# A change to a kernel

A Trainium2 kernel in raw Bass. Each change is traced through the code before it is run; then its result is given, and at the end why.

## The inputs

From the reference program:

~~~python
kernel_name = 'mk_perceiver_d1_seqx_r8_d3f6a2'
~~~

The reference program's inputs, by name, type and shape:

~~~text
x: float32 [1, 128, 512]
ctx_4096: float32 [1, 2048, 512]
mask_BxSxS2_ff0: float32 [1, 128, 2048]
L0_xattn_wq: float32 [512, 4096]
L0_xattn_wk: float32 [512, 1024]
L0_xattn_wv: float32 [512, 1024]
L0_xattn_wo: float32 [4096, 512]
L0_attn_in_proj_w: float32 [18560, 512]
L0_attn_conv_w: float32 [10240, 1, 4]
L0_attn_conv_b: float32 [10240]
L0_attn_dt_bias: float32 [128]
L0_attn_A_log: float32 [128]
L0_attn_D: float32 [128]
L0_attn_norm_weight: float32 [8192]
L0_attn_out_proj_w: float32 [512, 8192]
L0_ffn_weight_quantized: int32 [131072]
L0_ffn_weight_scales: float32 [512, 32]
L0_ffn_weight_zero_points: int32 [512, 32]
L0_ffn_bias: float32 [512]
~~~

## The kernel

This version passes the check below. Parts that the changes do not touch are left out, as marked.

~~~python
from contextlib import ExitStack
import numpy as np
import concourse.bass as bass
from concourse import mybir
F32 = mybir.dt.float32
F32R = mybir.dt.float32r
F16 = mybir.dt.float16
I32 = mybir.dt.int32
ALU = mybir.AluOpType
ACT = mybir.ActivationFunctionType
X_AXIS = mybir.AxisListType.X
P = 128
DM = 512
KC = DM // P
SK = 2048
KB = SK // 512
KT = SK // P
G = 8
HG = 4
# ... lines 20 to 31 left out
PAIRS = (slice(0, KC // 2), slice(KC // 2, KC))
HALF_STEPS = KT // 2
# ... lines 34 to 37 left out
SUM_STEPS = (1, 3)
LAST_SPREAD = 12
VALUE_TURN = 9
def at_least(eng, sem, count):
    if not isinstance(count, int) or count > 0:
        eng.wait_ge(sem, count)
def keep_wait_apart(eng):
    eng.nop(nofuse=True)
def build(nc, x, mask, ctx_t, rope_k_cos, rope_k_sin, rope_q_cos, rope_q_sin, wk, wv, wq, wo, w_dt, w_bc,
          w_hs, w_gate, w_out, conv_w, conv_b, dt_bias, a_log, d_skip, norm_w, q_packed, q_scale, q_zero,
          q_bias, out):
    with ExitStack() as whole:
        def sb(name, shape, dt=F32, scope=whole):
            return scope.enter_context(nc.sbuf_tensor(name, shape, dt))
        xres = sb("xres", [P, DM])
        for_q = ExitStack()
        qx_lo = sb("qx_lo", [P, KC, P], F32R, for_q)
        qx_hi = sb("qx_hi", [P, KC, P], F32R, for_q)
        for_q.close()
        xn = sb("xn", [P, DM])
        bias_bc = sb("bias_bc", [P, DM])
        xnT = sb("xnT", [P, KC, P])
        ident = sb("ident", [P, P])
        ones = sb("ones", [P, P])
        ones_r = sb("ones_r", [P, P], F32R)
        ident_r = sb("ident_r", [P, P], F32R)
        stats = sb("stats", [P, 2, 6])
        mean_var = sb("mean_var", [P, 2])
        var_eps = sb("var_eps", [P, 1])
        rstd = sb("rstd", [P, 1])
        half_neg = sb("half_neg", [P, 1])
# ... lines 69 to 74 stand in the diff
        v_lo = sb("v_lo", [P, KT, DH], F32R, attn)
        cos_k = sb("cos_k", [P, SK], F32, attn)
        sin_k = sb("sin_k", [P, SK], F32, attn)
        under_mask = ExitStack()
        high_23 = sb("high_23", [P, 2, SK], F16, under_mask)
        under_mask.close()
        mask_sb = sb("mask_sb", [P, SK], F32, attn)
        under_parts = ExitStack()
        high_01 = sb("high_01", [P, 2, SK], F16, under_parts)
        under_parts.close()
        pt_hi_01 = sb("pt_hi_01", [P, 2, 512], F32R, attn)
        pt_lo_01 = sb("pt_lo_01", [P, 2, 512], F32R, attn)
        third = ExitStack()
# ... lines 88 to 91 left out
        third.close()
        to_turn = ExitStack()
        rope_a_r = sb("rope_a_r", [P, 2, 512], F32R, to_turn)
        rope_b_r = sb("rope_b_r", [P, 2, 512], F32R, to_turn)
        to_turn.close()
# ... lines 97 to 100 left out
        wqo_hi = sb("wqo_hi", [P, KC, 512], F32R, attn)
        under_weights = ExitStack()
        pt_hi_third = sb("pt_hi_third", [P, 512], F32R, under_weights)
        under_weights.close()
        wk_hi = sb("wk_hi", [P, KC, DH], F32R, attn)
        wv_hi = sb("wv_hi", [P, KC, DH], F32R, attn)
        arriving = ExitStack()
        wk_raw = sb("wk_raw", [P, KC, DH], F32, arriving)
        wv_raw = sb("wv_raw", [P, KC, DH], F32, arriving)
        wqo_raw = sb("wqo_raw", [P, KC, 512], F32, arriving)
        arriving.close()
        under_weights = ExitStack()
        pt_lo_third = sb("pt_lo_third", [P, 512], F32R, under_weights)
        under_weights.close()
        wk_lo = sb("wk_lo", [P, KC, DH], F32R, attn)
        wv_lo = sb("wv_lo", [P, KC, DH], F32R, attn)
        wqo_lo = sb("wqo_lo", [P, KC, 512], F32R, attn)
        pt_hi = [pt_hi_01[:, 0, :], pt_hi_01[:, 1, :], pt_hi_third[:, :]]
        pt_lo = [pt_lo_01[:, 0, :], pt_lo_01[:, 1, :], pt_lo_third[:, :]]
# ... lines 120 to 128 left out
        stage = ExitStack()
        ctx_raw = sb("ctx_raw", [P, KB, KC, 512], F32, stage)
        stage.close()
        output = ExitStack()
        attn_hi = sb("attn_hi", [P, HG, P], F32R, output)
        attn_lo = sb("attn_lo", [P, HG, P], F32R, output)
        output.close()
        turned = ExitStack()
        probs_r = sb("probs_r", [P, HG, SK], F32R, turned)
        turned.close()
        in_halves = ExitStack()
        halves = sb("halves", [P, HG, 2, SK], F16, in_halves)
        in_halves.close()
        probs = sb("probs", [P, HG, SK], F32, attn)
        attn.close()
        mam = ExitStack()
        arriving = ExitStack()
        w_gate_sb = sb("w_gate_sb", [P, 2, KC, 512], F32, arriving)
        arriving.close()
# ... lines 148 to 160 left out
        early = ExitStack()
        digits = sb("digits", [P, KC, DM // 2, 2], I32, early)
        early.close()
        early = ExitStack()
        levels = sb("levels", [P, KC, DM], F32, early)
        early.close()
        wT = sb("wT", [P, KC, DM], F32, mam)
        second_bc = ExitStack()
        w_bc_sb = sb("w_bc_sb", [P, 2, KC, 512], F32, second_bc)
        second_bc.close()
        w_out_lo = sb("w_out_lo", [P, 2, KC, 512], F32R, mam)
        weights = sb("weights", [P, KC, DM], F32, mam)
        last_y = ExitStack()
        y_last_hi = sb("y_last_hi", [P, 4, P], F32R, last_y)
        y_last_lo = sb("y_last_lo", [P, 4, P], F32R, last_y)
        last_y.close()
# ... lines 177 to 180 left out
        pre = ExitStack()
        bc_acc = sb("bc_acc", [P, 4 * BCC, P], F32, pre)
        bc_act = sb("bc_act", [P, 4 * BCC, P], F32, pre)
        pre.close()
# ... lines 185 to 194 left out
        to_turn = ExitStack()
        y_r = sb("y_r", [P, 2, 512], F32R, to_turn)
        to_turn.close()
        y = sb("y", [P, 2, 512], F32, mam)
        conv = sb("conv", [P, 2, 4, P], F32, mam)
        to_turn = ExitStack()
        hsT_r = sb("hsT_r", [P, 2, 4, P], F32R, to_turn)
        to_turn.close()
# ... lines 203 to 209 left out
        mam.close()
# ... lines 211 to 237 left out
        names = """consts_ready rounded_ready mask_in bias_in wk_in wv_in
            wq_in wo_in out_stored xres_half_added norm_stats norm_agg norm_eps norm_rstd xn_ready xnT_mm xnT_ready
            qx_hi_ready qx_lo_ready first_wq_hi first_wq_lo wq_hi_ready wq_lo_ready wo_hi_ready wo_lo_ready
            attn_hi_ready attn_lo_ready ctx_hi_ready ctx_lo_ready wk_hi_ready wk_lo_ready wv_hi_ready wv_lo_ready
            kproj_ready krope_mul krope_add k_hi_ready k_lo_ready qproj_ready qrope_mul qrope_add qT_mm qT_hi_ready
            qT_lo_ready vproj_ready v_copied vT_mm v_hi_ready v_lo_ready scores_ready scores_masked neg_max_ready
            probs_ready high_half_ready low_half_ready pv_step pT_mm pt_hi_ready pt_lo_ready pv_ready inv_sum_ready inv_hi_ready inv_lo_ready diag_ready
# ... lines 245 to 255 left out
        turned_high = [whole.enter_context(nc.semaphore(f"turned_high{i}")) for i in range(2)]
        turned_low = [whole.enter_context(nc.semaphore(f"turned_low{i}")) for i in range(2)]
# ... lines 258 to 262 left out
        def _(sp):
# ... lines 264 to 271 left out
            for i, two in enumerate(PAIRS):
                sp.dma_start(ctx_raw[:, 0, two, :], ctx_t[:, two, 0:512]).then_inc(first_ctx_in[i], 16)
            sp.dma_start(wqo_raw[:, :, :], wq[0]).then_inc(s["wq_in"], 16)
# ... lines 275 to 285 left out
            sp.wait_ge(s["qproj_ready"], 1)
            sp.dma_start(wqo_raw[:, :, :], wq[1]).then_inc(s["wq_in"], 16)
            sp.wait_ge(s["kproj_ready"], KB)
# ... lines 289 to 291 left out
            def turn_low(g, h):
                sp.wait_ge(s["low_half_ready"], HG * g + h + 1)
                keep_wait_apart(sp)
                sp.dma_start_transpose(halves[:, h, 1, :].rearrange("p (t q) -> p t q", q=P), halves[:, h, 0, :])\
                    .then_inc(turned_low[h % 2], 16)
            def turn_high(g, h):
                sp.wait_ge(turned_low[h % 2], 32 * g + 16 * (h // 2 + 1))
                keep_wait_apart(sp)
                sp.dma_start_transpose(halves[:, h, 0, :].rearrange("p (t q) -> p t q", q=P), high_half[h])\
                    .then_inc(turned_high[h // 2], 16)
            def reload_mask(g):
# ... lines 303 to 310 stand in the diff
                turn_high(g, 1)
            def turn_last_heads(g):
                turn_low(g, 2)
                turn_low(g, 3)
                turn_high(g, 2)
                turn_high(g, 3)
            with sp.Fori(2, G) as g:
                turn_first_heads(g - 2)
                turn_last_heads(g - 2)
                reload_mask(g - 2)
                sp.wait_ge(s["pv_step"], KT * (g - 1) - 1)
# ... lines 322 to 325 left out
                sp.dma_start(wqo_raw[:, :, :], wq[g]).then_inc(s["wq_in"], 16)
            turn_first_heads(G - 2)
            turn_last_heads(G - 2)
            reload_mask(G - 2)
            sp.wait_ge(s["oproj_ready"], HG * (G - 1))
            sp.dma_start(wqo_raw[:, :, :], wo[G - 1]).then_inc(s["wo_in"], 16)
# ... lines 332 to 334 left out
            sp.wait_ge(s["vproj_ready"], KB * G)
# ... lines 336 to 351 left out
            sp.wait_ge(s["scores_ready"], HG * KB * G)
# ... lines 353 to 390 left out
            for i, cols in enumerate(HALVES):
# ... lines 392 to 395 left out
        def _(pe):
# ... lines 397 to 400 left out
            def turn_identity(count, spare):
                for _ in range(count):
# ... lines 403 to 414 left out
            def project_k_block(g, b):
# ... lines 416 to 425 left out
                last.then_inc(s["kproj_ready"], 1)
            def project_q(g):
                if first_head(g):
                    pe.wait_ge(s["qx_lo_ready"], 1)
                for c in range(KC):
                    if first_head(g) and c == 0:
                        pe.wait_ge(s["first_wq_lo"], 1)
                    elif first_head(g) and c == 2:
                        pe.wait_ge(s["wq_lo_ready"], 1)
                    elif not first_head(g) and c % 2 == 0:
                        pe.wait_ge(s["wq_lo_ready"], 2 * g + c // 2)
                    last = pairs(oq_bank[:, :], qx_hi[:, c, :], qx_lo[:, c, :], wqo_hi[:, c, :], wqo_lo[:, c, :],
                                 c == 0, c == KC - 1)
                last.then_inc(s["qproj_ready"], 1)
# ... lines 440 to 486 left out
            def scores(g):
                pe.wait_ge(s["qT_lo_ready"], g + 1)
                for h in range(HG):
                    for b in range(KB):
                        j = KB * h + b
                        if h == 0:
                            if b in (0, KB - 1):
                                pe.wait_ge(s["xres_ready"], HG * g + 16 - HG + b // 3 + 1)
                            pe.wait_ge(s["k_lo_ready"], KB * g + b + 1)
# ... lines 496 to 498 left out
                        pairs(ring_a[b][:, :], qT_hi[:, h, :], qT_lo[:, h, :], k_hi[:, b * 512:(b + 1) * 512],
                              k_lo[:, b * 512:(b + 1) * 512], True, True).then_inc(s["scores_ready"], 1)
                    if h == 0:
                        transpose_v_block(g, KB - 1)
            def spread_inverse_sums(hi, lo):
                pe.matmul(oq_bank[:, :].rearrange("p (h t) -> p h t", h=HG), ones_r[:, :], hi, start=True, stop=False)
                pe.matmul(oq_bank[:, :].rearrange("p (h t) -> p h t", h=HG), ones_r[:, :], lo, start=False, stop=True)\
                    .then_inc(s["bcast_mm"], 1)
            def values(g, u):
                pair, step = u // HALF_STEPS, u % HALF_STEPS
                pe.wait_ge(s["pt_hi_ready"], KT * g + u + 1)
                pe.wait_ge(s["pt_lo_ready"], KT * g + u + 1)
                for j in range(2):
                    tile, cols = 2 * step + j, HALVES[j]
                    last = pairs(out_pair_bank[pair][:, 0:DM // 2], v_hi[:, tile, :], v_lo[:, tile, :],
                                 pt_hi[u % 3][:, cols], pt_lo[u % 3][:, cols], tile == 0, tile == KT - 1)
                last.then_inc(s["pv_step"], 1)
            def attend(g):
                project_v_block(g + 1, 1)
                project_v_block(g + 1, 2)
                for u in range(KT):
                    if u == HALF_STEPS:
                        pe.wait_ge(s["inverse_ready"], g + 1)
                    values(g, u)
                    if u == VALUE_TURN:
                        transpose_v_block(g + 1, 0)
                    if u == VALUE_TURN + 3:
                        transpose_v_block(g + 1, 1)
                project_v_block(g + 1, 3)
            def last_transpose(u):
                pair, tile = u // HALF_STEPS, 2 * (u % HALF_STEPS)
                if u == 0:
                    pe.wait_ge(s["probs_ready"], HG * (G - 1) + 2)
                    pe.wait_ge(s["v_lo_ready"], KB * G)
                elif u == HALF_STEPS:
                    pe.wait_ge(s["probs_ready"], HG * G - 1)
                    pe.wait_ge(s["last_exp"], KB)
                if u >= 2:
                    pe.wait_ge(s["pt_lo_ready"], KT * (G - 1) + u - 1)
                for j in range(4):
                    last = pe.transpose(ring_b[(u + 1) % 2][:, j * P:(j + 1) * P].bitcast(F32R),
                                        probs_r[:, 2 * pair + j % 2, (tile + j // 2) * P:(tile + j // 2 + 1) * P],
                                        ident_r[:, :])
                last.then_inc(s["pT_mm"], 1)
            def last_values(u):
                pair, step = u // HALF_STEPS, u % HALF_STEPS
                pe.wait_ge(s["pt_lo_ready"], KT * (G - 1) + u + 1)
                for j in range(2):
                    tile, cols = 2 * step + j, HALVES[j]
                    last = pairs(last_pv_bank[pair][:, 0:DM // 2], v_hi[:, tile, :], v_lo[:, tile, :],
                                 last_pt_hi[u % 3][:, cols], last_pt_lo[u % 3][:, cols], tile == 0,
                                 tile == KT - 1)
                if step == HALF_STEPS - 1:
                    last.then_inc(s["pv_ready"], 1)
            def last_project_out(pair, half):
                dst, cols = (oq_bank, bank[0])[half], HALVES[half]
                pe.wait_ge(s["attn_lo_ready"], 2 * (G - 1) + pair + 1)
                for h in (2 * pair, 2 * pair + 1):
                    last = pairs(dst[:, 0:DM // 2], attn_hi[:, h, :], attn_lo[:, h, :], wqo_hi[:, h, cols],
                                 wqo_lo[:, h, cols], h == 0, h == HG - 1)
                if pair == 1:
                    last.then_inc(s["half_mm"], 1)
            def attend_last():
                for u in range(KT):
                    if u == 2:
                        pe.wait_ge(s["scores_masked"], HG * KB * G - KB + 1)
# ... lines 565 to 572 left out
                last_values(KT - 2)
                pe.wait_ge(s["wo_lo_ready"], G)
                last_project_out(0, 0)
                last_values(KT - 1)
# ... lines 577 to 580 left out
            def project_out(g):
                pe.wait_ge(s["wo_lo_ready"], g + 1)
                pe.wait_ge(s["inverse_ready"], g + 1)
                for h in range(HG):
                    pe.wait_ge(s["attn_lo_ready"], 2 * g + h // 2 + 1)
                    pairs(head_out_bank[h][:, :], attn_hi[:, h, :], attn_lo[:, h, :], wqo_hi[:, h, :],
                          wqo_lo[:, h, :], True, True).then_inc(s["oproj_ready"], 1)
# ... lines 588 to 604 left out
            with pe.Fori(0, G - 1) as g:
# ... lines 606 to 610 left out
            scores(G - 1)
# ... lines 612 to 648 left out
            def last_out(i, half):
                n = CH // 2 - 1
                hi, lo = ((y_gT_hi, y_gT_lo), (y_last_hi, y_last_lo))[i]
# ... lines 652 to 655 left out
                for t in range(4):
                    pe.wait_ge(s["ygT_lo_ready"], 4 * (2 * n + i) + t + 1)
                    last = pairs(dst[:, 0:DM // 2], hi[:, t, :], lo[:, t, :], w_out_hi[:, i, t, cols],
# ... lines 659 to 739 left out
            for g in range(G):
# ... lines 741 to 758 left out
            pe.wait_ge(s["weights_ready"], 2)
            for c in range(KC):
                transpose_weights(c)
            transpose_norm(3)
            for dst, cols in zip((bank[5], bank[0]), HALVES):
                for c in range(KC):
                    pe.wait_ge(s["xnT_ready"], 2 + c // 2)
                    pe.wait_ge(s["wT_ready"], c + 1)
                    last = pe.matmul(dst[:, 0:DM // 2], xnT[:, c, :], wT[:, c, cols], start=c == 0, stop=c == KC - 1)
                last.then_inc(s["ffn_mm"], 1)
        @block.scalar
        def _(act):
# ... lines 771 to 779 stand in the diff
                               out_pair_bank[pair][:, 0:DM // 2], ACT.Copy).then_inc(s["attn_hi_ready"], 1)
            def q_high(g):
                act.wait_ge(s["qT_mm"], g + 1)
                act.activation(qT_hi[:, :, :].rearrange("p h t -> p (h t)"), ring_b[0][:, :], ACT.Copy)\
                    .then_inc(s["qT_hi_ready"], 1)
            def k_high(g, b):
                act.wait_ge(s["krope_add"], KB * g + b + 1)
                act.activation(k_hi[:, b * 512:(b + 1) * 512], rope_a[:, (b + 1) % 2, :], ACT.Copy)\
# ... lines 788 to 794 stand in the diff
                for h in range(HG):
                    act.wait_ge(s["neg_max_ready"], HG * g + h + 1)
                    act.activation(probs[:, h, :], probs[:, h, :], ACT.Exp, bias=neg_max[:, h:h + 1],
                                   accum_out=row_sum[:, h:h + 1]).then_inc(s["probs_ready"], 1)
                    act.wait_ge(s["probs_ready"], HG * g + h + 1)
                    if h == 2:
                        act.wait_ge(s["scores_masked"], HG * KB * (g + 1))
                    act.activation(high_half[h], probs[:, h, :], ACT.Copy, scale=HALF_SCALE)\
                        .then_inc(s["high_half_ready"], 1)
            def turned_high_parts(g):
                for u in range(KT):
                    pair, step = u // HALF_STEPS, u % HALF_STEPS
                    if step == 0:
                        act.wait_ge(turned_high[pair], 32 * (g + 1))
                    if u == 2:
                        act.wait_ge(s["kproj_ready"], KB * (g + 2))
                    if u >= 3:
                        act.wait_ge(s["pv_step"], KT * g + u - 2)
                    act.activation(pt_hi[u % 3].rearrange("p (t h q) -> p t h q", t=2, h=2),
                                   halves[:, 2 * pair:2 * pair + 2, 0, 2 * step * P:2 * (step + 1) * P]
                                   .rearrange("p h (t q) -> p t h q", t=2), ACT.Copy).then_inc(s["pt_hi_ready"], 1)
                    if u == SUM_STEPS[1]:
                        act.wait_ge(s["inv_sum_ready"], g + 1)
# ... lines 818 to 823 stand in the diff
                    if u == 7:
                        k_high(g + 1, 3)
                    if u == HALF_STEPS:
                        v_copy(g + 1, 1)
                    if u == HALF_STEPS + 2:
                        attn_high(g, 0)
                    if u == VALUE_TURN + 3:
                        v_high(g + 1, 0)
            def v_copy(g, b):
                act.wait_ge(s["vproj_ready"], KB * g + b + 1)
                act.wait_ge(s["krope_add"], KB * g + (KB - 1 if b == 0 else KB))
                if b >= 2:
                    act.wait_ge(s["vT_mm"], KB * g + b - 1)
                act.activation(rope_b[:, (b + 1) % 2, :], v_bank[b][:, :], ACT.Copy).then_inc(s["v_copied"], 1)
            def v_high(g, b):
                act.wait_ge(s["vT_mm"], KB * g + b + 1)
                act.activation(v_hi[:, 4 * b:4 * b + 4, :].rearrange("p t d -> p (t d)"), ring_b[b % 2][:, :],
                               ACT.Copy).then_inc(s["v_hi_ready"], 1)
# ... lines 842 to 853 left out
            def last_exps():
                for h in range(HG - 1):
                    act.wait_ge(s["neg_max_ready"], HG * (G - 1) + h + 1)
                    act.activation(probs[:, h, :], probs[:, h, :], ACT.Exp, bias=neg_max[:, h:h + 1],
                                   accum_out=row_sum[:, h:h + 1]).then_inc(s["probs_ready"], 1)
            def last_attn_high(pair):
                act.wait_ge(s["attn_out_ready"], pair + 1)
                act.activation(attn_hi[:, 2 * pair:2 * pair + 2, :].rearrange("p h t -> p (h t)"),
                               probs[:, 1, 256 * pair:256 * (pair + 1)], ACT.Copy).then_inc(s["attn_hi_ready"], 1)
            def last_pt_high():
                for u in range(KT):
                    if u == 2:
                        act.wait_ge(s["k_lo_ready"], KB * G)
                    if u % 2 == 1 and u // 2 < KB:
                        if u == 1:
                            act.wait_ge(s["neg_max_ready"], HG * G)
                        last_exp_block(u // 2)
                    act.wait_ge(s["pT_mm"], u + 1)
                    act.activation(last_pt_hi[u % 3], ring_b[(u + 1) % 2][:, :], ACT.Copy).then_inc(s["pt_hi_ready"], 1)
                    if u == LAST_SPREAD:
                        act.wait_ge(s["bcast_mm"], 1)
                        act.activation(probs[:, 2, 0:512], oq_bank[:, :], ACT.Copy).then_inc(s["bcast_ready"], 1)
                    if u == KT - 2:
                        last_attn_high(0)
            def ctx_high(b, pieces=slice(0, KC)):
                act.activation(ctx_hi[:, pieces, b * 512:(b + 1) * 512], ctx_raw[:, b, pieces, :], ACT.Copy)\
                    .then_inc(s["ctx_hi_ready"], 1)
            act.wait_ge(first_ctx_in[0], 16)
            ctx_high(0, PAIRS[0])
            act.wait_ge(s["xnT_mm"], 1)
            act.activation(qx_hi[:, :, :].rearrange("p c t -> p (c t)"), oq_bank[:, :], ACT.Copy)\
                .then_inc(s["qx_hi_ready"], 1)
            act.wait_ge(first_ctx_in[1], 16)
            ctx_high(0, PAIRS[1])
            act.wait_ge(s["wq_in"], 16)
            for two, done in zip(PAIRS, (s["first_wq_hi"], s["wq_hi_ready"])):
                act.activation(wqo_hi[:, two, :], wqo_raw[:, two, :], ACT.Copy).then_inc(done, 1)
            act.wait_ge(ctx_in[1], 16)
            ctx_high(1, PAIRS[0])
            ctx_high(1, PAIRS[1])
            def first_v_copy(b):
                act.wait_ge(s["vproj_ready"], b + 1)
                act.wait_ge(s["ctx_lo_ready"], 2 * b + 2)
                act.activation(first_v[b], first_v_bank[b][:, :], ACT.Copy).then_inc(s["v_copied"], 1)
            act.wait_ge(ctx_in[2], 16)
            ctx_high(2, PAIRS[0])
            ctx_high(2, PAIRS[1])
# ... lines 901 to 914 left out
            act.activation(rope_b[:, 0, :], first_v_bank[KB - 1][:, :], ACT.Copy).then_inc(s["v_copied"], 1)
            v_high(0, 2)
            with act.Fori(0, G - 1) as g:
# ... lines 918 to 923 left out
            v_high(G - 1, KB - 1)
# ... lines 925 to 928 left out
            act.activation(xnT[:, :, :].rearrange("p c t -> p (c t)"), oq_bank[:, :], ACT.Copy)\
                .then_inc(s["xnT_ready"], 1)
            act.wait_ge(s["xnT_ready"], 1)
            act.activation(xnT_hi[:, :, :], xnT[:, :, :], ACT.Copy).then_inc(s["xnT_hi_ready"], 1)
            act.wait_ge(s["small_in"], 112)
            act.activation(alog_bc[:, :], alog_bc[:, :], ACT.Exp).then_inc(s["neg_a"], 1)
            act.activation(same_step_bank[:, :].rearrange("p (h l) -> p h l", h=4),
                           ident[:, :].unsqueeze(1).broadcast_to([P, 4, P]), ACT.Copy).then_inc(s["same_step_ready"], 1)
# ... lines 937 to 940 left out
            for i in range(BCC):
# ... lines 942 to 950 left out
                if i == 2:
                    act.wait_ge(gate_in[0], 32)
                    act.activation(w_gate_hi[:, :, :], w_gate_sb[:, 0, :, :], ACT.Copy)\
# ... lines 954 to 959 left out
            def gate_high(n, i):
                act.wait_ge(gate_in[i], 16 * n + 32)
                act.activation(w_gate_hi[:, :, :], w_gate_sb[:, i, :, :], ACT.Copy).then_inc(s["gate_hi_ready"], 1)
            def out_high(n, i):
# ... lines 964 to 968 left out
                act.activation(w_out_hi[:, i, :, :], w_out_sb[:, i, :, :], ACT.Copy).then_inc(s["wout_hi_ready"], 1)
# ... lines 970 to 1026 left out
            act.activation(squares[:, :], hs_bank(0, 1)[:, :], ACT.Copy).then_inc(s["second_hs_copied"], 1)
# ... lines 1028 to 1036 left out
            def wT_copy(c):
                act.wait_ge(s["wT_mm"], c + 1)
                act.activation(wT[:, c, :], bank[1 + c][:, :], ACT.Copy).then_inc(s["wT_ready"], 1)
            for c in range(KC - 1):
                wT_copy(c)
            for half, cols in enumerate(HALVES):
                act.wait_ge(s["xnT_mm"], 3 + half)
                act.activation(xnT[:, PAIRS[half], :].rearrange("p c t -> p (c t)"),
                               (oq_bank, bank[6])[half][:, cols], ACT.Copy).then_inc(s["xnT_ready"], 1)
            wT_copy(KC - 1)
        @block.vector
        def _(dve):
# ... lines 1049 to 1052 left out
            def layer_norm(n, meanwhile=None):
# ... lines 1054 to 1058 left out
                dve.tensor_scalar(xn[:, :], xres[:, :], mean_var[:, 0:1], rstd[:, 0:1], ALU.subtract, ALU.mult)\
                    .then_inc(s["xn_ready"], 1)
            def k_rotate_part(g, b, part):
                blk, slot = slice(b * 512, (b + 1) * 512), (b + 1) % 2
                if part == 0:
                    dve.tensor_tensor(rope_a[:, slot, :], ring_a[b][:, :], cos_k[:, blk], ALU.mult)
                elif part == 1:
                    dve.tensor_tensor(rope_b[0:64, slot, :], ring_a[b][64:128, :], sin_k[64:128, blk], ALU.mult)
                elif part == 2:
                    dve.tensor_tensor(rope_b[64:128, slot, :], ring_a[b][0:64, :], sin_k[0:64, blk], ALU.mult)\
                        .then_inc(s["krope_mul"], 1)
                else:
                    dve.wait_ge(s["krope_mul"], KB * g + b + 1)
                    dve.tensor_tensor(rope_a[:, slot, :], rope_a[:, slot, :], rope_b[:, slot, :], ALU.add)\
                        .then_inc(s["krope_add"], 1)
            def k_rotate(g, b):
                dve.wait_ge(s["kproj_ready"], KB * g + b + 1)
                if b == 0 and not (isinstance(g, int) and g == 0):
                    dve.wait_ge(s["k_lo_ready"], KB * g)
                    dve.wait_ge(s["vT_mm"], KB * g)
                if b == 1:
                    dve.wait_ge(s["qT_mm"], g + 1)
                if b >= 2:
                    dve.wait_ge(s["k_lo_ready"], KB * g + b - 1)
                for part in range(4):
                    k_rotate_part(g, b, part)
            def q_rotate(g):
                dve.wait_ge(s["qproj_ready"], g + 1)
                q = oq_bank[:, :].rearrange("p (h two d) -> p h two d", h=HG, two=2)
                qb = rope_b[:, 0, :].rearrange("p (h two d) -> p h two d", h=HG, two=2)
# ... lines 1089 to 1097 left out
            def q_low(g):
                dve.wait_ge(s["qT_hi_ready"], g + 1)
                dve.tensor_tensor(qT_lo[:, :, :].rearrange("p h t -> p (h t)"), ring_b[0][:, :],
                                  qT_hi[:, :, :].rearrange("p h t -> p (h t)").bitcast(F32), ALU.subtract)\
                    .then_inc(s["qT_lo_ready"], 1)
            def low_half(g, h):
                dve.wait_ge(s["high_half_ready"], HG * g + h + 1)
                dve.scalar_tensor_tensor(halves[:, h, 0, :], probs[:, h, :], HALF_SCALE, high_half[h], ALU.mult,
                                         ALU.subtract).then_inc(s["low_half_ready"], 1)
            def q_and_k(g):
                low_half(g - 1, 0)
                low_half(g - 1, 1)
                k_rotate(g, 0)
# ... lines 1111 to 1113 left out
                k_rotate(g, 1)
            def v_low(g, b):
                dve.wait_ge(s["v_hi_ready"], KB * g + b + 1)
                dve.tensor_tensor(v_lo[:, 4 * b:4 * b + 4, :].rearrange("p t d -> p (t d)"), ring_b[b % 2][:, :],
                                  v_hi[:, 4 * b:4 * b + 4, :].rearrange("p t d -> p (t d)").bitcast(F32),
                                  ALU.subtract).then_inc(s["v_lo_ready"], 1)
# ... lines 1120 to 1123 left out
            def mask_scores(g):
                for h in range(HG):
                    for b in range(KB):
                        dve.wait_ge(s["mask_in"], 16 * (g + 1))
                        dve.wait_ge(s["scores_ready"], HG * KB * g + KB * h + b + 1)
                        keep_wait_apart(dve)
# ... lines 1130 to 1135 left out
                    if h == 0:
                        v_low(g, KB - 1)
                row_max(g, HG - 1)
            first_three, fourth = slice(0, HG - 1), slice(HG - 1, HG)
            def last_invert(heads, count):
                dve.reciprocal(inv_sum[:, heads], row_sum[:, heads]).then_inc(s["inv_sum_ready"], 1)
                dve.wait_ge(s["inv_sum_ready"], count)
            def last_split_inverse(heads, count):
                dve.tensor_scalar(inv_hi[:, heads], inv_sum[:, heads], 1.0, None, ALU.mult)\
                    .then_inc(s["inv_hi_ready"], 1)
                dve.wait_ge(s["inv_hi_ready"], count)
                dve.tensor_tensor(inv_lo[:, heads], inv_sum[:, heads], inv_hi[:, heads].bitcast(F32), ALU.subtract)\
# ... lines 1148 to 1152 left out
            def last_sums_step(t):
                if t == 2:
                    dve.wait_ge(s["probs_ready"], HG * G - 1)
                    last_invert(first_three, G)
# ... lines 1157 to 1163 left out
                if t == 8:
# ... lines 1165 to 1168 left out
                    last_invert(fourth, G + 1)
# ... lines 1170 to 1175 left out
            def last_scale_out(pair):
                two = slice(256 * pair, 256 * (pair + 1))
                dve.wait_ge(s["bcast_ready"], 1)
                dve.wait_ge(s["pv_ready"], 1 + pair)
                dve.tensor_tensor(probs[:, 1, two], last_pv_bank[pair][:, 0:DM // 2], probs[:, 2, two], ALU.mult)\
                    .then_inc(s["attn_out_ready"], 1)
            def last_attn_low(pair):
                two = slice(2 * pair, 2 * pair + 2)
                dve.wait_ge(s["attn_hi_ready"], 2 * (G - 1) + pair + 1)
                dve.tensor_tensor(attn_lo[:, two, :].rearrange("p h t -> p (h t)"),
                                  probs[:, 1, 256 * pair:256 * (pair + 1)],
                                  attn_hi[:, two, :].rearrange("p h t -> p (h t)").bitcast(F32), ALU.subtract)\
                    .then_inc(s["attn_lo_ready"], 1)
            def inverse_sums(g):
                dve.wait_ge(s["probs_ready"], HG * (g + 1))
# ... lines 1191 to 1221 stand in the diff
                    dve.tensor_tensor(last_pt_lo[t % 3], ring_b[(t + 1) % 2][:, :], last_pt_hi[t % 3].bitcast(F32),
                                      ALU.subtract)\
                        .then_inc(s["pt_lo_ready"], 1)
                    last_sums_step(t)
                    if t == KT - 3:
                        last_scale_out(0)
                    if t == KT - 2:
                        last_attn_low(0)
            def add_head(g, h):
                dve.wait_ge(s["oproj_ready"], HG * g + h + 1)
                dve.wait_ge(s["xres_ready"], 16 + HG * g + h)
                dve.scalar_tensor_tensor(xres[:, :], head_out_bank[h][:, :], inverse[:, h:h + 1], xres[:, :], ALU.mult,
                                         ALU.add).then_inc(s["xres_ready"], 1)
            def attn_low(g, pair):
                two = slice(2 * pair, 2 * pair + 2)
                dve.wait_ge(s["attn_hi_ready"], 2 * g + pair + 1)
                dve.tensor_tensor(attn_lo[:, two, :].rearrange("p h t -> p (h t)"), out_pair_bank[pair][:, 0:DM // 2],
                                  attn_hi[:, two, :].rearrange("p h t -> p (h t)").bitcast(F32), ALU.subtract)\
                    .then_inc(s["attn_lo_ready"], 1)
# ... lines 1241 to 1244 left out
            def ctx_low(b, i, pieces=slice(0, KC)):
                dve.wait_ge(s["ctx_hi_ready"], i)
                dve.tensor_tensor(ctx_lo[:, pieces, b * 512:(b + 1) * 512], ctx_raw[:, b, pieces, :],
                                  ctx_hi[:, pieces, b * 512:(b + 1) * 512].bitcast(F32), ALU.subtract)\
                    .then_inc(s["ctx_lo_ready"], 1)
            def first_k_rotate(b):
                dve.wait_ge(rope_k_in[b], 64 if b == 0 else 32)
                k_rotate(0, b)
            ctx_low(0, 1, PAIRS[0])
            dve.wait_ge(s["qx_hi_ready"], 1)
            dve.tensor_tensor(qx_lo[:, :, :].rearrange("p c t -> p (c t)"), oq_bank[:, :],
                              qx_hi[:, :, :].rearrange("p c t -> p (c t)").bitcast(F32), ALU.subtract)\
                .then_inc(s["qx_lo_ready"], 1)
            ctx_low(0, 2, PAIRS[1])
            for two, high, low in zip(PAIRS, ("first_wq_hi", "wq_hi_ready"), ("first_wq_lo", "wq_lo_ready")):
                dve.wait_ge(s[high], 1)
                dve.tensor_tensor(wqo_lo[:, two, :], wqo_raw[:, two, :], wqo_hi[:, two, :].bitcast(F32), ALU.subtract)\
                    .then_inc(s[low], 1)
            ctx_low(1, 3, PAIRS[0])
            ctx_low(1, 4, PAIRS[1])
            dve.wait_ge(rope_k_in[0], 64)
            q_rotate(0)
            ctx_low(2, 5, PAIRS[0])
            ctx_low(2, 6, PAIRS[1])
            first_k_rotate(0)
            q_low(0)
            first_k_rotate(1)
            ctx_low(3, 7)
            first_k_rotate(2)
            v_low(0, 0)
            first_k_rotate(3)
            v_low(0, 1)
            v_low(0, 2)
# ... lines 1278 to 1284 stand in the diff
                add_head(g, 1)
                add_head(g, 2)
                add_head(g, 3)
                v_low(g + 1, 2)
            def low_digits():
                dve.wait_ge(s["dequant_in"], 48)
                dve.tensor_scalar(digits[:, :, :, 0], packed[:, :, :], 15, None, ALU.bitwise_and)\
                    .then_inc(s["digits_ready"], 1)
            def high_digits():
                dve.tensor_scalar(digits[:, :, :, 1], packed[:, :, :], 4, None, ALU.arith_shift_right)\
                    .then_inc(s["digits_ready"], 1)
            def subtract_zeros(rows):
                dve.wait_ge(s["digits_ready"], 2)
                for o in rows:
                    dve.tensor_tensor(levels[:, o, :].rearrange("p (g k) -> p g k", g=QG),
                                      digits[:, o, :, :].rearrange("p (g k) two -> p g (k two)", g=QG),
                                      zero_sb[:, o, :].unsqueeze(2).broadcast_to([P, QG, DM // QG]), ALU.subtract)\
                        .then_inc(s["digits_off"], 1)
            mask_scores(G - 1)
# ... lines 1304 to 1306 left out
            for half, src in enumerate((oq_bank, bank[0])):
# ... lines 1308 to 1322 left out
            dve.tensor_tensor(xnT_lo[:, :, :], xnT[:, :, :], xnT_hi[:, :, :].bitcast(F32), ALU.subtract)\
# ... lines 1324 to 1377 left out
            def ygT_low(n, i, last_chunk=False):
                c = 2 * n + i
                for t in range(4):
                    if last_chunk or t == 0:
                        dve.wait_ge(s["ygT_hi_ready"], 4 * c + (2 * (t // 2 + 1) if last_chunk else 4))
                    hi, lo = (y_last_hi, y_last_lo) if last_chunk else (y_gT_hi, y_gT_lo)
                    dve.scalar_tensor_tensor(lo[:, t, :], ygT_bank(t, c)[:, t * P:(t + 1) * P],
                                             nw[:, bass.ds(4 * c + t, 1)], hi[:, t, :].bitcast(F32),
                                             ALU.mult, ALU.subtract).then_inc(s["ygT_lo_ready"], 1)
# ... lines 1387 to 1468 left out
            for half, src in enumerate((bank[6], bank[0])):
# ... lines 1470 to 1477 left out
            dve.tensor_scalar(xn[:, :], xres[:, :], mean_var[:, 0:1], None, ALU.subtract).then_inc(s["xn_ready"], 1)
# ... lines 1479 to 1481 left out
            dve.wait_ge(s["ffn_bias"], 1)
            dve.wait_ge(s["norm_rstd"], 3)
            for half, src in enumerate((bank[5], bank[0])):
                cols = HALVES[half]
                dve.wait_ge(s["ffn_mm"], half + 1)
                dve.scalar_tensor_tensor(xres[:, cols], src[:, 0:DM // 2], rstd[:, 0:1], xres[:, cols], ALU.mult,
                                         ALU.add).then_inc(s["ffn_added"], 1)
        @block.gpsimd
        def _(pool):
            def norm_scale(n):
                pool.wait_ge(s["norm_agg"], n)
# ... lines 1493 to 1500 stand in the diff
                pool.tensor_tensor(lo[:, :, :], raw[:, :, :], hi[:, :, :].bitcast(F32), ALU.subtract)\
                    .then_inc(lo_done, 1)
            def k_low(g, blocks=range(KB)):
                for b in blocks:
                    blk = slice(b * 512, (b + 1) * 512)
                    pool.wait_ge(s["k_hi_ready"], KB * g + b + 1)
                    pool.tensor_tensor(k_lo[:, blk], rope_a[:, (b + 1) % 2, :], k_hi[:, blk].bitcast(F32),
                                       ALU.subtract)\
                        .then_inc(s["k_lo_ready"], 1)
            def split_wk(g):
# ... lines 1511 to 1522 stand in the diff
            pool.memset(ones[:, :], 1.0).then_inc(s["consts_ready"], 1)
            pool.wait_ge(s["consts_ready"], 2)
            pool.tensor_copy(ones_r[:, :], ones[:, :]).then_inc(s["rounded_ready"], 1)
            pool.affine_select(out=ident[:, :], in_=ones[:, :], compare_op=ALU.is_equal, fill=0.0, base=0,
                               pattern=[[-1, P]], channel_multiplier=1).then_inc(s["consts_ready"], 1)
            pool.wait_ge(s["consts_ready"], 3)
            pool.tensor_copy(ident_r[:, :], ident[:, :]).then_inc(s["rounded_ready"], 1)
            norm_scale(1)
            split_wk(0)
            split_wv(0)
            k_low(0)
            def split_wq(g):
                pool.wait_ge(s["wq_hi_ready"], g + 1)
                for two in PAIRS:
                    pool.tensor_tensor(wqo_lo[:, two, :], wqo_raw[:, two, :], wqo_hi[:, two, :].bitcast(F32),
                                       ALU.subtract).then_inc(s["wq_lo_ready"], 1)
            split_wk(1)
# ... lines 1540 to 1556 stand in the diff
                pool.tensor_tensor(w_out_lo[:, i, :, :], w_out_sb[:, i, :, :], w_out_hi[:, i, :, :].bitcast(F32),
                                   ALU.subtract).then_inc(s["wout_lo_ready"], 1)
            def gate_low(n, i):
                pool.wait_ge(s["gate_hi_ready"], 2 * n + i + 1)
                pool.tensor_tensor(w_gate_lo[:, i, :, :], w_gate_sb[:, i, :, :], w_gate_hi[:, :, :].bitcast(F32),
                                   ALU.subtract).then_inc(s["gate_lo_ready"], 1)
            def last_gate_low():
                pool.wait_ge(s["gate_hi_ready"], CH)
                for two in PAIRS:
                    pool.tensor_tensor(w_gate_lo[:, 1, two, :], w_gate_sb[:, 1, two, :],
                                       w_gate_hi[:, two, :].bitcast(F32), ALU.subtract).then_inc(s["last_gate_lo"], 1)
            def group_norm(n):
# ... lines 1569 to 1571 left out
                keep_wait_apart(pool)
# ... lines 1573 to 1580 left out
            pool.tensor_tensor(w_gate_lo[:, 0, :, :], w_gate_sb[:, 0, :, :], w_gate_hi[:, :, :].bitcast(F32),
                               ALU.subtract).then_inc(s["first_gate_lo"], 1)
# ... lines 1583 to 1617 left out
def _rope_tables():
    freq = _F(1.0) / _F(10000.0) ** (np.arange(0, DH, 2, dtype=_F) / _F(DH))
    angle = np.arange(SK, dtype=_F)[:, None] * freq[None, :].astype(_F)
# ... lines 1621 to 1625 left out
def kernel(**inputs):
# ... lines 1627 to 1632 left out
    gate_end, hs_end, bc_end = INTER, 2 * INTER, 2 * INTER + 2 * G * NS
    k_cos, k_sin, q_cos, q_sin = _rope_tables()
    laid = {
        "x": a["x"][0],
        "mask": a["mask_BxSxS2_ff0"][0],
        "ctx_t": a["ctx_4096"][0].T.reshape(KC, P, SK).transpose(1, 0, 2),
# ... lines 1639 to 1642 left out
        "wo": a["L0_xattn_wo"].reshape(G, HG, DH, DM).transpose(0, 2, 1, 3),
# ... lines 1644 to 1668 left out
~~~

## The check

Each version is built for the chip and then run in the instruction-level simulator with its race detector on. The run must end, and the outputs must be finite and agree with the reference within bounds. A version can fail by a data race, a semaphore race, a deadlock, NaN or inf, wrong values, a read of memory that it has not written, or a refusal by the build. The simulator fills memory that was never written with NaN and refuses most reads of bytes that still belong to an earlier tile.

## Change 1, to the kernel above

~~~diff
--- before.py
+++ after.py
@@ -69,6 +69,13 @@
         attn = ExitStack()
         ctx_hi = sb("ctx_hi", [P, KC, SK], F32R, attn)
         ctx_lo = sb("ctx_lo", [P, KC, SK], F32R, attn)
+        under_k = ExitStack()
+        sb("k_hi_first", [P, SK // 2], F32R, under_k)
+        wo_raw_first = sb("wo_raw_first", [P, 2, 512], F32, under_k)
+        sb("k_lo_first", [P, SK // 2], F32R, under_k)
+        wo_raw_last = sb("wo_raw_last", [P, 2, 512], F32, under_k)
+        under_k.close()
+        wo_raw = [wo_raw_first, wo_raw_last]
         k_hi = sb("k_hi", [P, SK], F32R, attn)
         k_lo = sb("k_lo", [P, SK], F32R, attn)
         v_hi = sb("v_hi", [P, KT, DH], F32R, attn)
@@ -303,8 +310,9 @@
                 sp.wait_ge(turned_high[1], 32 * (g + 1))
                 sp.dma_start(mask_sb[:, :], mask).then_inc(s["mask_in"], 16)
             def turn_first_heads(g):
-                sp.wait_ge(s["qproj_ready"], g + 2)
-                sp.dma_start(wqo_raw[:, :, :], wo[g]).then_inc(s["wo_in"], 16)
+                sp.wait_ge(s["scores_ready"], HG * KB * (g + 1))
+                for i, two in enumerate(PAIRS):
+                    sp.dma_start(wo_raw[i][:, :, :], wo[g, :, two, :]).then_inc(s["wo_in"], 16)
                 turn_low(g, 0)
                 turn_low(g, 1)
                 turn_high(g, 0)
@@ -771,9 +779,6 @@
             def wq_high(g):
                 act.wait_ge(s["wq_in"], 16 * (g + 1))
                 act.activation(wqo_hi[:, :, :], wqo_raw[:, :, :], ACT.Copy).then_inc(s["wq_hi_ready"], 1)
-            def wo_high(g):
-                act.wait_ge(s["wo_in"], 16 * (g + 1))
-                act.activation(wqo_hi[:, :, :], wqo_raw[:, :, :], ACT.Copy).then_inc(s["wo_hi_ready"], 1)
             def attn_high(g, pair):
                 act.wait_ge(s["pv_step"], KT * g + HALF_STEPS * (pair + 1))
                 act.activation(attn_hi[:, 2 * pair:2 * pair + 2, :].rearrange("p h t -> p (h t)"),
@@ -788,7 +793,6 @@
                     .then_inc(s["k_hi_ready"], 1)
             def q_and_k_high(g):
                 k_high(g, 0)
-                wo_high(g - 1)
                 q_high(g)
                 k_high(g, 1)
             def exps_and_halves(g):
@@ -818,6 +822,7 @@
                         act.activation(inverse[:, :], inv_sum, ACT.Copy, scale=1.0 / HALF_SCALE)\
                             .then_inc(s["inverse_ready"], 1)
                     if u == 2:
+                        act.wait_ge(s["wo_lo_ready"], g + 1)
                         k_high(g + 1, 2)
                     if u == 4:
                         v_copy(g + 1, 0)
@@ -1191,31 +1196,13 @@
                 if not (isinstance(g, int) and g == 0):
                     dve.wait_ge(s["qT_mm"], g + 2)
                 dve.reciprocal(inv_sum, row_sum[:, :]).then_inc(s["inv_sum_ready"], 1)
-            def turned_low_parts(g):
-                for u in range(KT):
-                    pair, step = u // HALF_STEPS, u % HALF_STEPS
-                    if step == 0:
-                        dve.wait_ge(turned_high[pair], 32 * (g + 1))
-                    if u == 2:
-                        dve.wait_ge(s["kproj_ready"], KB * (g + 2))
-                    if u >= 3:
-                        dve.wait_ge(s["pv_step"], KT * g + u - 2)
-                    dve.tensor_copy(pt_lo[u % 3].rearrange("p (t h q) -> p t h q", t=2, h=2),
-                                    halves[:, 2 * pair:2 * pair + 2, 1, 2 * step * P:2 * (step + 1) * P]
-                                    .rearrange("p h (t q) -> p t h q", t=2)).then_inc(s["pt_lo_ready"], 1)
-                    if u == SUM_STEPS[0]:
-                        inverse_sums(g)
-                    if u == 2:
-                        k_rotate(g + 1, 2)
-                        dve.wait_ge(s["k_lo_ready"], KB * (g + 1) + 2)
-                    if 3 <= u <= 6:
-                        k_rotate_part(g + 1, 3, u - 3)
-                    if u == 7:
-                        q_low(g + 1)
-                    if u == HALF_STEPS + 4:
-                        attn_low(g, 0)
-                    if u == VALUE_TURN + 4:
-                        v_low(g + 1, 0)
+            def rotations_and_lows(g):
+                k_rotate(g + 1, 2)
+                inverse_sums(g)
+                q_low(g + 1)
+                k_rotate(g + 1, 3)
+                attn_low(g, 0)
+                v_low(g + 1, 0)
             def last_low_parts():
                 for t in range(KT):
                     dve.wait_ge(s["pt_hi_ready"], KT * (G - 1) + t + 1)
@@ -1278,7 +1265,7 @@
             with dve.Fori(0, G - 1) as g:
                 mask_scores(g)
                 q_and_k(g + 1)
-                turned_low_parts(g)
+                rotations_and_lows(g)
                 attn_low(g, 1)
                 v_low(g + 1, 1)
                 add_head(g, 0)
@@ -1493,8 +1480,8 @@
                 pool.tensor_scalar(var_eps[:, :], mean_var[:, 1:2], EPS, None, ALU.add).then_inc(s["norm_eps"], 1)
                 pool.wait_ge(s["norm_eps"], n)
                 pool.tensor_tensor(rstd[:, :], var_eps[:, :], half_neg[:, :], ALU.pow).then_inc(s["norm_rstd"], 1)
-            def split_weight(raw, hi, lo, arrived, hi_done, lo_done, g):
-                pool.wait_ge(arrived, 16 * (g + 1))
+            def split_weight(raw, hi, lo, arrived, hi_done, lo_done, g, count=None):
+                pool.wait_ge(arrived, 16 * (g + 1) if count is None else count)
                 keep_wait_apart(pool)
                 pool.tensor_copy(hi[:, :, :], raw[:, :, :]).then_inc(hi_done, 1)
                 pool.wait_ge(hi_done, g + 1)
@@ -1511,12 +1498,37 @@
                 split_weight(wk_raw, wk_hi, wk_lo, s["wk_in"], s["wk_hi_ready"], s["wk_lo_ready"], g)
             def split_wv(g):
                 split_weight(wv_raw, wv_hi, wv_lo, s["wv_in"], s["wv_hi_ready"], s["wv_lo_ready"], g)
+            def wo_high(g):
+                pool.wait_ge(s["wo_in"], 32 * (g + 1))
+                pool.wait_ge(s["qproj_ready"], g + 2)
+                keep_wait_apart(pool)
+                for i, two in enumerate(PAIRS):
+                    last = pool.tensor_copy(wqo_hi[:, two, :], wo_raw[i][:, :, :])
+                last.then_inc(s["wo_hi_ready"], 1)
+            def turned_low_parts(g):
+                for u in range(KT):
+                    pair, step = u // HALF_STEPS, u % HALF_STEPS
+                    if u == 0:
+                        pool.wait_ge(turned_high[0], 32 * (g + 1))
+                    if u == HALF_STEPS:
+                        pool.wait_ge(turned_low[0], 32 * (g + 1))
+                        pool.wait_ge(turned_low[1], 32 * (g + 1))
+                    if u == 2:
+                        pool.wait_ge(s["kproj_ready"], KB * (g + 2))
+                    if u >= 3:
+                        pool.wait_ge(s["pv_step"], KT * g + u - 2)
+                    keep_wait_apart(pool)
+                    pool.tensor_copy(pt_lo[u % 3].rearrange("p (t h q) -> p t h q", t=2, h=2),
+                                     halves[:, 2 * pair:2 * pair + 2, 1, 2 * step * P:2 * (step + 1) * P]
+                                     .rearrange("p h (t q) -> p t h q", t=2)).then_inc(s["pt_lo_ready"], 1)
+                    if u == 2:
+                        k_low(g + 1, range(1, 3))
             def wo_low_quarters(g):
                 for h in range(HG):
                     if h == 0:
                         pool.wait_ge(s["wo_hi_ready"], g + 1)
-                    last = pool.tensor_tensor(wqo_lo[:, h, :], wqo_raw[:, h, :], wqo_hi[:, h, :].bitcast(F32),
-                                              ALU.subtract)
+                    last = pool.tensor_tensor(wqo_lo[:, h, :], wo_raw[h // 2][:, h % 2, :],
+                                              wqo_hi[:, h, :].bitcast(F32), ALU.subtract)
                     if h == HG - 1:
                         last.then_inc(s["wo_lo_ready"], 1)
             pool.memset(half_neg[:, :], -0.5).then_inc(s["consts_ready"], 1)
@@ -1540,17 +1552,22 @@
             split_wv(1)
             with pool.Fori(1, G - 1) as g:
                 split_wq(g)
+                wo_high(g - 1)
+                wo_low_quarters(g - 1)
                 k_low(g, range(1))
-                wo_low_quarters(g - 1)
-                k_low(g, range(1, KB))
+                turned_low_parts(g - 1)
+                k_low(g, range(3, KB))
                 pool.wait_ge(s["pv_step"], KT * g - 1)
                 split_wk(g + 1)
                 split_wv(g + 1)
             split_wq(G - 1)
+            wo_high(G - 2)
+            wo_low_quarters(G - 2)
             k_low(G - 1, range(1))
-            wo_low_quarters(G - 2)
-            k_low(G - 1, range(1, KB))
-            split_weight(wqo_raw, wqo_hi, wqo_lo, s["wo_in"], s["wo_hi_ready"], s["wo_lo_ready"], G - 1)
+            turned_low_parts(G - 2)
+            k_low(G - 1, range(3, KB))
+            split_weight(wqo_raw, wqo_hi, wqo_lo, s["wo_in"], s["wo_hi_ready"], s["wo_lo_ready"], G - 1,
+                         32 * (G - 1) + 16)
             norm_scale(2)
             def out_low(n, i):
                 pool.wait_ge(s["wout_hi_ready"], 2 * n + i + 1)
~~~

### Trace

1. Hunks in order.
- Allocation: `k_hi_first`, `wo_raw_first`, `k_lo_first`, `wo_raw_last` are overlaid on `k_hi` and `k_lo`.
- SP: `wo[g]` goes as two DMAs into `wo_raw`, behind `scores_ready` instead of `qproj_ready`; `wo_in` rises 32 per group.
- ACT: `wo_high` is removed from its stream, and `k_high(g + 1, 2)` gains a wait on `wo_lo_ready`.
- DVE: `turned_low_parts` becomes `rotations_and_lows`.
- Pool: `split_weight` takes `count`; `wo_high` and `turned_low_parts` are new there; `wo_low_quarters` reads `wo_raw`; the loop is reordered.

2. Overlay bytes. `k_hi` and `k_lo` are 2048 x 4 = 8192 bytes each. The four temporaries are 4096 bytes each, in order. So `wo_raw_first` is `k_hi` columns 1024 to 2047 (blocks 2 and 3) and `wo_raw_last` is `k_lo` columns 1024 to 2047. They close before `k_hi` is taken, so no space is added.

3. Can the wo DMA overwrite K while it is needed? It waits `scores_ready >= HG * KB * (g + 1)`: 16 at g=0, 64 at g=3, 112 at g=6. That is every score matmul of group g, and PE completes matmuls in order. Those matmuls had waited `k_lo_ready`, so the ACT and Pool accesses of K(g) are behind it too.

4. Can K(g+1) overwrite wo early? Blocks 0 and 1 lie in the untouched halves. `k_high(g + 1, 2)` follows `act.wait_ge(s["wo_lo_ready"], g + 1)`, and `k_high(g + 1, 3)` comes later on ACT. `wo_lo_ready` rises on the fourth Pool subtraction, after both readers of `wo_raw`. `k_low` of blocks 2 and 3 waits `k_hi_ready`, which follows from that ACT wait. Both overlaid halves are guarded.

5. Shapes and counts. `wo` is laid out (G, 128, 4, 512), so `wo[g, :, two, :]` is [128, 2, 512], matching each destination. `turn_first_heads` runs for g = 0..5 in the loop and for 6 after it: 7 x 32 = 224. The last load adds 16, and the wait is `32 * (G - 1) + 16` = 240. Each wait in `wo_high` needs both DMAs complete. Group 1's increments cannot arrive early, since they sit behind scores(1). `wo_hi_ready` reaches 7 before the final split asks for 8.

6. `wqo_hi` and `wqo_lo`. Pool's `wo_high(g)` waits `qproj_ready >= g + 2`, so PE has read wq(g+1). PE's `project_q(g + 1)` waited for the `wq_lo_ready` of `split_wq(g + 1)`, so that split's reads of `wqo_hi` come first. The first of the two copies carries no increment, but `wo_hi_ready` rises on the second, later copy of the same engine, and the reader is behind `wo_hi_ready`. The next `wq_high` must follow `project_out`; its printed neighbours are partly left out, but `project_out` waits `wo_lo_ready`, so any guard on it covers Pool as well.

7. Do the low parts on Pool read finished transposes? At u=0 the wait is `turned_high[0] >= 32 * (g + 1)`. `turn_high(g, 0)` and `(g, 1)` are issued only after `turned_low[0]` and `turned_low[1]` reached 32g + 16, so both low transposes have landed. At u=8 both `turned_low` semaphores must reach 32(g + 1), which covers heads 2 and 3. The high transposes still in flight write `halves[:, h, 0, :]`; Pool reads index 1, which is disjoint.

8. `pt_lo` slots. `pt_lo_01` lies under `high_01`; Pool writes it after `turned_high[0]`, when both DMA reads have ended, and DVE's `low_half` reads came before those transposes. Slot 2 shares `wk_lo`: u=2 waits `kproj_ready >= KB * (g + 2)`. From u=3, `pv_step >= KT * g + u - 2` means value step u-3 has freed the slot. `split_wk` waits for 15 steps of the group, and the last slot-2 step is u=14, inside that count.

9. `halves` shares bytes with `probs`. DVE no longer reads the low halves itself, so what keeps `mask_scores(g + 1)` from overwriting Pool's source? DVE runs `attn_low(g, 1)` first, which waits for ACT's `attn_high(g, 1)`, which waits `pv_step >= KT * (g + 1)`. PE reached that only after `pt_lo_ready >= KT * (g + 1)`. All sixteen Pool reads are therefore complete. The attn buffers under head 0's high half are written after pair 0's eight steps.

10. Waits lost with the removed DVE block: `turned_high`, `kproj_ready`, `k_lo_ready`, `pv_step`. `k_rotate` carries its own `kproj_ready` and `k_lo_ready` waits, so rope slot 1 waits for `k_lo` block 0 and slot 0 for block 1. `v_low(g + 1, 0)` still waits `v_hi_ready`, and the v transpose follows values(9), past tiles 0..3 of pair 1. `q_low(g + 1)` now runs earlier, perhaps before ACT copies `inv_sum`. The definition of `inv_sum` is among left-out lines, so an alias there cannot be judged.

11. Is there a wait cycle? Pool for g+1: `split_wq`, `wo_high` (needs scores(g), its DMA and project_q(g+1)), `wo_low`, `k_low` 0. DVE `k_rotate(g + 1, 2)` needs only `k_low` 0 beyond its kproj. ACT at u=2 needs `wo_lo_ready` and that rotation. Pool at u=2 then does `k_low` 1 and 2, needing ACT's u=2. DVE continues with `inverse_sums`, `q_low` and `k_rotate` 3, which needs `k_low` 1. ACT at u=3 needs `inv_sum_ready` and one value step; values(0) needs only the u=0 parts. ACT at u=7 needs `k_rotate` 3, already free. `values(g, 8)` needs `inverse_ready` from u=3. `k_low` 0 now sits behind project_q, but in the printed code PE reads `k_lo` only in `scores(g + 1)`, later. The chain moves forward.

12. Legality. Pool reads SBUF only: F16 to F32R copies with three free dimensions, and F32 to F32R copies as `split_weight` already does. No Pool operand is in PSUM. `keep_wait_apart` follows the new waits before the copies.

13. Weighing. The riskiest new access is the wo load over K blocks 2 and 3, closed by `sp.wait_ge(s["scores_ready"], HG * KB * (g + 1))` before it and `act.wait_ge(s["wo_lo_ready"], g + 1)` after it. The Pool reads of `halves` close through `pv_step`. The remaining doubt is unseen aliases and PE's left-out order. The forecast is a pass.

Verdict before the run: it passes the check (chance of passing: 77 in 100).

### Result

The version passed the check.

## Why change 1 passed

A near version failed with a data race:

~~~text
RaceCondition: Single-core race (core 0)
WRITE(wqo_raw) without proper synchronization with prior op READ(wqo_lo) which is PE instruction #228, but this WRITE is only synchronized with PE instructions through #190. The current op is SDMA packets on HWDGE queue of SP (qSPDynamicHW) engines 0,1,2,3,4,5,6,7,8,9,10,11,12,13,14,15 (#23 on engine 0).
Prior Instruction I-653 :  PE Matmult out=[dt.float32@bank7_set:[[512, 128], [1, 512]]] in=[dt.float32r@wqo_lo_set:[[2048, 128], [1, 512]], dt.float32r@qx_hi_set:[[512, 128], [1, 128]]] start_tensor_calc=False stop_tensor_calc=False tile_size=(128, 128) tile_position=(0, 0) 
[cut]
~~~

From that version to this one (the hunks that bear on the fault; 2 others are left out):

~~~diff
--- before.py
+++ after.py
@@ -70,4 +70,11 @@
         ctx_hi = sb("ctx_hi", [P, KC, SK], F32R, attn)
         ctx_lo = sb("ctx_lo", [P, KC, SK], F32R, attn)
+        under_k = ExitStack()
+        sb("k_hi_first", [P, SK // 2], F32R, under_k)
+        wo_raw_first = sb("wo_raw_first", [P, 2, 512], F32, under_k)
+        sb("k_lo_first", [P, SK // 2], F32R, under_k)
+        wo_raw_last = sb("wo_raw_last", [P, 2, 512], F32, under_k)
+        under_k.close()
+        wo_raw = [wo_raw_first, wo_raw_last]
         k_hi = sb("k_hi", [P, SK], F32R, attn)
         k_lo = sb("k_lo", [P, SK], F32R, attn)
@@ -304,6 +311,7 @@
                 sp.dma_start(mask_sb[:, :], mask).then_inc(s["mask_in"], 16)
             def turn_first_heads(g):
-                sp.wait_ge(s["wq_lo_ready"], 2 * g + 3)
-                sp.dma_start(wqo_raw[:, :, :], wo[g]).then_inc(s["wo_in"], 16)
+                sp.wait_ge(s["scores_ready"], HG * KB * (g + 1))
+                for i, two in enumerate(PAIRS):
+                    sp.dma_start(wo_raw[i][:, :, :], wo[g, :, two, :]).then_inc(s["wo_in"], 16)
                 turn_low(g, 0)
                 turn_low(g, 1)
@@ -815,4 +823,5 @@
                             .then_inc(s["inverse_ready"], 1)
                     if u == 2:
+                        act.wait_ge(s["wo_lo_ready"], g + 1)
                         k_high(g + 1, 2)
                     if u == 4:
@@ -1491,14 +1500,18 @@
                 split_weight(wv_raw, wv_hi, wv_lo, s["wv_in"], s["wv_hi_ready"], s["wv_lo_ready"], g)
             def wo_high(g):
-                pool.wait_ge(s["wo_in"], 16 * (g + 1))
+                pool.wait_ge(s["wo_in"], 32 * (g + 1))
                 pool.wait_ge(s["qproj_ready"], g + 2)
                 keep_wait_apart(pool)
-                pool.tensor_copy(wqo_hi[:, :, :], wqo_raw[:, :, :]).then_inc(s["wo_hi_ready"], 1)
+                for i, two in enumerate(PAIRS):
+                    last = pool.tensor_copy(wqo_hi[:, two, :], wo_raw[i][:, :, :])
+                last.then_inc(s["wo_hi_ready"], 1)
             def turned_low_parts(g):
                 for u in range(KT):
                     pair, step = u // HALF_STEPS, u % HALF_STEPS
-                    if step == 0:
-                        pool.wait_ge(turned_low[0], 32 * g + 16 * (pair + 1))
-                        pool.wait_ge(turned_low[1], 32 * g + 16 * (pair + 1))
+                    if u == 0:
+                        pool.wait_ge(turned_high[0], 32 * (g + 1))
+                    if u == HALF_STEPS:
+                        pool.wait_ge(turned_low[0], 32 * (g + 1))
+                        pool.wait_ge(turned_low[1], 32 * (g + 1))
                     if u == 2:
                         pool.wait_ge(s["kproj_ready"], KB * (g + 2))
@@ -1515,6 +1528,6 @@
                     if h == 0:
                         pool.wait_ge(s["wo_hi_ready"], g + 1)
-                    last = pool.tensor_tensor(wqo_lo[:, h, :], wqo_raw[:, h, :], wqo_hi[:, h, :].bitcast(F32),
-                                              ALU.subtract)
+                    last = pool.tensor_tensor(wqo_lo[:, h, :], wo_raw[h // 2][:, h % 2, :],
+                                              wqo_hi[:, h, :].bitcast(F32), ALU.subtract)
                     if h == HG - 1:
                         last.then_inc(s["wo_lo_ready"], 1)
~~~

`wqo_raw` and `wqo_lo` occupy the same bytes. The `arriving` stack holds `wk_raw`, `wv_raw`, `wqo_raw` and closes, and `wk_lo`, `wv_lo`, `wqo_lo` then take the same offsets. A wo load into `wqo_raw` therefore overwrites what `project_q` reads as `wqo_lo`.

The near version loaded `wqo_raw` after `sp.wait_ge(s["wq_lo_ready"], 2 * g + 3)`. At g=0 that is 3: one increment from group 0 and two from group 1. It proves Pool finished splitting wq(1), not that PE used it. The message names that pair: a DMA WRITE(wqo_raw) against a PE READ(wqo_lo) with `qx_hi`, ordered only through #190 while the read is #228. The original kernel was protected by `sp.wait_ge(s["qproj_ready"], g + 2)`.

This version drops that SP wait but sends wo to `wo_raw`, under the second halves of `k_hi` and `k_lo`. The load waits `scores_ready` at `HG * KB * (g + 1)`, so group g's K has been read. Pool writes the low part of wo into `wqo_lo` only after `pool.wait_ge(s["qproj_ready"], g + 2)` in `wo_high`. `act.wait_ge(s["wo_lo_ready"], g + 1)` keeps K block 2 off `wo_raw` until Pool has read it. The rule, from code and message: a DMA into aliased bytes must follow the last reader under the other name.

The trace in hindsight. Steps 3 and 4 decided it: the load follows every score of its group, and K blocks 2 and 3 follow `wo_lo_ready`. Step 6 supplied the `qproj_ready` wait that orders the rewriting of `wqo_hi` and `wqo_lo`. What is missing is the overlay of `wqo_raw` on `wqo_lo`, one reason the old SP wait was needed (it also held ACT's `wo_high` off `wqo_hi`); moving the destination, together with Pool's own `qproj_ready` wait, is what made dropping it safe. Step 6 on the next `wq_high` and step 10 on an `inv_sum` alias rested on left-out lines; the simulator run reported no fault from either. Chip behaviour: not run.

To carry over. When a DMA's wait is replaced or its destination moved, list every name sharing the old and the new bytes, and check that whoever still writes those bytes waits for the last reader under each name, not merely the writer's completion.
